# Graph aggregation layer followed by a top-2 mixture-of-experts feed-forward layer

A Trainium2 kernel in raw Bass, and a series of changes to it. Each change is traced through the code, then its result is given.

The kernel normalises `x` into `z_sb`, multiplies it by adjacency chunks streamed through the five-slot `adj_sb` ring, and accumulates one 512-node group at a time in PSUM. Group 0 uses full fp32 chunks; in later groups the first `SPLIT` chunks are split by Scalar and Vector into high and low parts for three `F32R` products. After each group the router picks two experts per node, and Pool scatters the normalised rows into per-expert regions of `dispatched_rows`. A tile table built from the expert counts then drives runtime loops that load weights and rows, run the `up` and `down` products of each tile, and scatter the answers, which are finally gated and added to `x_sb`. Counted semaphores order the engines, and `Steps.after` makes Pool and Vector wait for their own earlier instructions.

## The inputs

The reference program's inputs, by name, type and shape:

~~~text
x: float32 [4096, 128]
adj: float32 [4096, 4096]
L0_gnn_kernel: float32 [128, 128]
L0_gnn_bias: float32 [128]
L0_gnn_beta: float32 [4096]
L0_ffn_Wr: float32 [128, 64]
L0_ffn_br: float32 [64]
L0_ffn_W1: float32 [64, 128, 256]
L0_ffn_b1: float32 [64, 256]
L0_ffn_W2: float32 [64, 256, 128]
L0_ffn_b2: float32 [64, 128]
~~~

## The kernel

This version passes the check below.

~~~python
from contextlib import ExitStack
import numpy as np
import concourse.bass as bass
from concourse import mybir
ALU = mybir.AluOpType
ACT = mybir.ActivationFunctionType
AX_X = mybir.AxisListType.X
F32 = mybir.dt.float32
F32R = mybir.dt.float32r
BF16 = mybir.dt.bfloat16
I32 = mybir.dt.int32
U32 = mybir.dt.uint32
P = 128
N = 4096
D = 128
H = 256
E = 64
K = 2
EPS = 1e-5
HC = H // P
TILES = N // P
GT = 4
NT = 2 * GT
GN = GT * P
GROUPS = N // GN
CJ = 4
CHUNKS = TILES // CJ
ROW = D + 4
ANSWER = D
PAD_DMAS = 8
PAD_RUN = 8
PAD_BLOCKS = P // PAD_RUN // PAD_DMAS
PADS = ((0, 0, 1, 0, 1, 0, 0, 1), (0, 1, 0, 1, 1, 1, 1, 0))
EXPERT_ROWS = N
NO_ANSWER = 1 << 20
SKIP = 1 << 21
B1_COL = H + HC * D
B2_COL = B1_COL + HC
WCOLS = B2_COL + 1
QUAD = 4
SLOTS = 8
SP_SLOTS = 4
BUFS, DEEP = 2, 4
TILE_CAP = N * K // P + E
OCTETS = TILE_CAP // SLOTS
SPLIT = 7
PARTS = 3
RING = 5
BATCHES = ((0, 4), (4, 4), (8, 8), (16, 8), (24, 8))
X_BEFORE = (1, 3, 4, 5)
OUT_CH = 4
OUT_STEPS = TILES // OUT_CH
def batch_of(j):
    return max(b for b, (first, _) in enumerate(BATCHES) if first <= j)
def dve_half(b):
    first, count = BATCHES[b]
    return range(first, first + count // 2)
def act_half(b):
    first, count = BATCHES[b]
    return range(first + count // 2, first + count)
def z_made(j):
    b = batch_of(j)
    earlier = BATCHES[b][0] // 2
    if j in dve_half(b):
        return "dve", earlier + j - dve_half(b)[0] + 1
    return "act", earlier + j - act_half(b)[0] + 1
def chunk_no(g, k):
    return g * CHUNKS + k
def is_split(g, k):
    return g > 0 and k < SPLIT
def split_no(g, k):
    return (g - 1) * SPLIT + k
def chunk_of_split(m):
    return chunk_no(m // SPLIT + 1, m % SPLIT)
def slot_of(g, k):
    return chunk_no(g, k) % RING
def landed(g, k):
    return 16 * (chunk_no(g, k) // RING + 1)
def lone_wait(eng, semaphore, value, passed):
    eng.wait_ge(semaphore, value)
    eng.sem_inc(passed, 1)
class Steps:
    def __init__(self, eng, sem):
        self.eng, self.sem, self.n = eng, sem, 0
    def after(self, instruction):
        instruction.then_inc(self.sem, 1)
        self.n += 1
        self.eng.wait_ge(self.sem, self.n)
def program(nc, x, adj_t, gnn_w, gnn_b, beta, wr, br, w_pack, out):
    rows = nc.dram_tensor("dispatched_rows", [E * EXPERT_ROWS, ROW], F32).ap()
    y_tok = nc.dram_tensor("expert_answers", [N * K, D], F32).ap()
    with ExitStack() as ctx:
        def sb(name, shape, dt=F32):
            return ctx.enter_context(nc.sbuf_tensor(name, shape, dt))
        def sem(name):
            return ctx.enter_context(nc.semaphore(name))
        def psum(name, cols):
            return ctx.enter_context(nc.psum_tensor(name, [P, cols], F32))
        agg_ps = [psum("bank0", 512), psum("bank1", 512)]
        pair = psum("bank_pair23", 1024)
        turn_ps = psum("bank4", 512)
        logit_bank = psum("bank5", 512)
        rank_bank = psum("bank6", 512)
        spare_bank = psum("bank7", 512)
        gnn_ps = pair[:].rearrange("p (b c) -> p b c", b=2)[:, :, 0:2 * (D + 1)].rearrange("p b (t f) -> p b t f", t=2)
        logit_ps = logit_bank[:, 0:GT * E].rearrange("p (t e) -> p t e", t=GT)
        rank_ps = rank_bank[:, 0:GT * E].rearrange("p (t e) -> p t e", t=GT)
        wrow_ps = spare_bank
        xt_ps = [rank_bank, spare_bank]
        up_ps = agg_ps
        down_ps = [pair[:, 0:512], pair[:, 512:1024], turn_ps[:], logit_bank[:]]
        last_ps = pair
        adj_sb = sb("adj_ring", [P, RING, CJ, GN])
        z_hi = sb("z_hi", [P, SPLIT * CJ, D], F32R)
        z_lo = sb("z_lo", [P, SPLIT * CJ, D], F32R)
        high = sb("adj_high", [P, PARTS, CJ, GN], F32R)
        low = sb("adj_low", [P, PARTS, CJ, GN], F32R)
        x_sb = sb("x_sb", [P, TILES, D])
        z_sb = sb("z_sb", [P, TILES, D])
        gnn_w_sb = sb("gnn_w_sb", [P, D])
        gnn_wd = sb("gnn_w_and_degree", [P, D + 1])
        gnn_b_sb = sb("gnn_b_sb", [P, D])
        wr_sb = sb("wr_sb", [P, E])
        br_sb = sb("br_sb", [P, E])
        beta_sb = sb("beta_sb", [P, TILES])
        ident = sb("ident", [P, P])
        last_row = sb("last_row", [P, P])
        before = sb("before", [P, P], BF16)
        ones_b = sb("ones_b", [P, P], BF16)
        ones_f = sb("ones_f", [P, P])
        iota_e = sb("iota_e", [P, E])
        iota_back = sb("iota_back", [P, 1])
        iota_part = sb("iota_part", [P, 1])
        answer_tab = sb("answer_tab", [P, TILES, K])
        eps_sb = sb("eps_sb", [P, 1])
        pad_rows = sb("pad_rows", [P, PAD_RUN * ROW])
        stats = sb("stats", [P, NT, 6])
        mv = sb("mv", [P, NT, 2])
        stats0 = sb("stats0", [P, 2, NT, 6])
        mv0 = sb("mv0", [P, TILES, 2])
        root0 = sb("root0", [P, TILES])
        rstd0 = sb("rstd0", [P, TILES])
        shift0_sb = sb("shift0_sb", [P, TILES])
        std = sb("std", [P, NT])
        rstd = sb("rstd", [P, NT])
        shift = sb("shift", [P, GT])
        zi = sb("zi", [P, GT, D])
        diag = sb("diag", [P, GT, P])
        agg_sb = sb("agg_sb", [P, GN])
        scale = sb("scale", [P, 2, 2])
        payload = sb("payload", [P, 2, GT, K, ROW])
        z1t = sb("z1t", [P, GN])
        logits = sb("logits", [P, GT, E])
        top = sb("top", [P, GT, 8])
        top_i = sb("top_i", [P, GT, 8], U32)
        chosen = sb("chosen", [P, GT, K])
        hot = sb("hot", [P, GT, K, E])
        mask = sb("mask", [P, GT, E], BF16)
        seen = sb("seen", [P, E], BF16)
        more = sb("more", [P, E])
        diff = sb("diff", [P, TILES])
        ex = sb("ex", [P, TILES])
        den = sb("den", [P, TILES])
        gates = sb("gates", [P, TILES, K])
        work = sb("work", [P, GT, K, E])
        rank = sb("rank", [P, GT * K])
        slot = sb("slot", [P, 2, GT * K], I32)
        spare = sb("spare", [P, E])
        cnt_i = sb("cnt_i", [P, E], I32)
        tiles_i = sb("tiles_i", [P, E], I32)
        tiles_f = sb("tiles_f", [P, E])
        upto = sb("upto", [P, E])
        past = sb("past", [P, E])
        lw = sb("lw", [P, E])
        own_spare = sb("own_spare", [P, E])
        in_use, expert, first, latest, wanted, taken_row, start_row, again = (
            sb(name, [P, 1])[:] for name in ("in_use", "expert", "first", "latest", "wanted", "taken_row", "start_row", "again"))
        lst = sb("lst", [P, 2])
        q_i = sb("q_i", [P, 2], I32)
        again_diag = sb("again_diag", [P, P])
        skip_tab = sb("skip_tab", [P, P + 1])
        table = sb("table", [2, P], I32)
        ring = adj_sb[:].rearrange("p k u n -> p (k u n)")
        taken = 0
        def in_ring(cols, pattern, **sizes):
            nonlocal taken
            taken += cols
            assert taken <= RING * CJ * GN
            return ring[:, taken - cols:taken].rearrange(pattern, **sizes)
        w_sb = in_ring(SLOTS * WCOLS, "p (s c) -> p s c", s=SLOTS)
        xin = in_ring(SLOTS * ROW, "p (s c) -> p s c", s=SLOTS)
        xt_sb = sb("xt_sb", [P, 2, P])
        h_sb = in_ring(DEEP * HC * P, "p (b c t) -> p b c t", b=DEEP, c=HC)
        y_sb = in_ring(SLOTS * D, "p (s f) -> p s f", s=SLOTS)
        ans = sb("ans", [P, SLOTS], I32)
        taken = 0
        y_in = in_ring(TILES * K * D, "p (t k f) -> p t k f", t=TILES, k=K)
        x_in = [sem(f"x_in{b}") for b in range(len(BATCHES))]
        params_in = sem("params_in")
        adj_in = [sem(f"adj_in{k}") for k in range(RING)]
        prefilled = sem("prefilled")
        consts = sem("consts")
        ones_ready = sem("ones_ready")
        eps_ready = sem("eps_ready")
        z_ones = sem("z_ones")
        passed = sem("passed")
        pool_own = sem("pool_own")
        dve_own = sem("dve_own")
        var0 = sem("var0")
        std0 = sem("std0")
        shift0 = sem("shift0")
        z_by_dve = sem("z_by_dve")
        z_by_act = sem("z_by_act")
        z_hi_ready = sem("z_hi_ready")
        z_lo_ready = sem("z_lo_ready")
        hi_ready = sem("hi_ready")
        lo_ready = sem("lo_ready")
        bias_zero = sem("bias_zero")
        wrow_done = sem("wrow_done")
        wd_ready = sem("wd_ready")
        chunk_used = sem("chunk_used")
        own_ready = sem("own_ready")
        agg_done = sem("agg_done")
        agg_copied = sem("agg_copied")
        gnn_done = sem("gnn_done")
        var1 = sem("var1")
        std1 = sem("std1")
        shift_ready = sem("shift_ready")
        z1_ready = sem("z1_ready")
        z1_turned = sem("z1_turned")
        z1t_ready = sem("z1t_ready")
        logits_done = sem("logits_done")
        mask_ready = sem("mask_ready")
        seen_ready = sem("seen_ready")
        rank_done = sem("rank_done")
        diff_ready = sem("diff_ready")
        ex_ready = sem("ex_ready")
        slots_ready = sem("slots_ready")
        payload_free = sem("payload_free")
        scattered = sem("scattered")
        total_done = sem("total_done")
        list_ready = sem("list_ready")
        list_turned = sem("list_turned")
        table_ready = sem("table_ready")
        skip_ready = sem("skip_ready")
        tile_in = [sem(f"tile_in{s}") for s in range(SLOTS)]
        x_turned = sem("x_turned")
        xt_ready = sem("xt_ready")
        up_done = sem("up_done")
        h_ready = sem("h_ready")
        down_done = sem("down_done")
        y_ready = sem("y_ready")
        y_out = [sem(f"y_out{s}") for s in range(SLOTS)]
        y_back = [sem(f"y_back{c}") for c in range(OUT_STEPS)]
        gates_done = sem("gates_done")
        scaled = sem("scaled")
        o_ready = sem("o_ready")
        stored = sem("stored")
        def quads_in_use(eng):
            return eng.value_load(table[1:2, 0:1], min_val=TILE_CAP // 2 // QUAD, max_val=TILE_CAP // QUAD)
        def load_starts(engine, first, tiles):
            return nc.values_load_multi_w_load_instructions(
                table[0:1, bass.ds(first, tiles)], engines=[engine], min_val=0, max_val=E * EXPERT_ROWS - P)[1]
        def load_weights(eng, start, s):
            eng.dma_start(w_sb[:, s], w_pack[bass.ds(start // EXPERT_ROWS, 1)].rearrange("a p c -> (a p) c")).then_inc(tile_in[s], 16)
        def load_rows(eng, start, s):
            eng.dma_start(xin[:, s], rows[bass.ds(start, P), :]).then_inc(tile_in[s], 16)
        def load_tile(eng, start, s):
            load_weights(eng, start, s)
            load_rows(eng, start, s)
        def ahead(eng, turn, half, quads, steps):
            start, end = half * QUAD, half * QUAD + QUAD
            alike = end - max(distance for distance, _ in steps)
            def run(tiles, with_next):
                for s in tiles:
                    for distance, step in steps:
                        n = s + distance
                        if n < end or with_next:
                            if n < SLOTS:
                                step(turn, n)
                            else:
                                step(turn + 1, n - SLOTS)
            run(range(start, alike), False)
            if quads is None:
                run(range(alike, end), True)
            else:
                with eng.If(turn * 2 + (half + 1) < quads):
                    run(range(alike, end), True)
                with eng.If(turn * 2 + (half + 1) >= quads):
                    run(range(alike, end), False)
        SP, ACTIVATION = mybir.EngineType.SP, mybir.EngineType.Activation
        def group(g):
            return slice(g * GT, g * GT + GT)
        block = ctx.enter_context(nc.Block())
        @block.sync
        def _(sp):
            x_tiles = x.rearrange("(p t) f -> p t f", p=P)
            def load_x(b):
                first, count = BATCHES[b]
                sp.dma_start(x_sb[:, first:first + count], x_tiles[:, first:first + count]).then_inc(x_in[b], 16)
            load_x(0)
            def load_chunk(g, k):
                before_n = chunk_no(g, k) - RING
                if before_n >= 0:
                    before_g, before_k = before_n // CHUNKS, before_n % CHUNKS
                    if is_split(before_g, before_k):
                        sp.wait_ge(lo_ready, split_no(before_g, before_k) + 1)
                    else:
                        sp.wait_ge(chunk_used, before_n + 1)
                s = slot_of(g, k)
                sp.dma_start(adj_sb[:, s], adj_t[g, k]).then_inc(adj_in[s], 16)
            for k in range(CHUNKS):
                load_chunk(0, k)
                if k < len(X_BEFORE) - 1:
                    for b in range(X_BEFORE[k], X_BEFORE[k + 1]):
                        load_x(b)
                if k == 1:
                    sp.wait_ge(bias_zero, 1)
                    sp.dma_start(gnn_w_sb[:], gnn_w).then_inc(params_in, 16)
                    sp.dma_start(beta_sb[:], beta).then_inc(params_in, 16)
                    sp.dma_start(gnn_b_sb[P - 1:P, :], gnn_b.partition_broadcast(1)).then_inc(params_in, 16)
                    sp.dma_start(wr_sb[:], wr).then_inc(params_in, 16)
                    sp.dma_start(br_sb[:], br.partition_broadcast(P)).then_inc(params_in, 16)
            sp.wait_ge(consts, 1)
            blocks = rows.rearrange("(e s r) c -> e s (r c)", e=E, r=PAD_RUN)
            padded = 0
            for g in range(1, GROUPS):
                for k in range(CHUNKS):
                    load_chunk(g, k)
                    for _ in range(PADS[g - 1][k] if g <= len(PADS) else 0):
                        start = padded // PAD_BLOCKS % 2 * E
                        sp.dma_start(blocks[:, padded:padded + PAD_BLOCKS],
                                     pad_rows[start:start + E, None, :].to_broadcast([E, PAD_BLOCKS, PAD_RUN * ROW])).then_inc(prefilled, 16)
                        padded += PAD_BLOCKS
            assert padded == P // PAD_RUN
            def next_tile(start, turn, s):
                sp.wait_ge(down_done, turn * SLOTS + (s + 1 + DEEP))
                load_tile(sp, start, s)
            sp.wait_ge(table_ready, 1)
            starts = load_starts(SP, 0, SP_SLOTS)
            for s in range(SP_SLOTS):
                load_weights(sp, starts[s], s)
            sp.wait_ge(scattered, 16 * TILES * K)
            for s in range(SP_SLOTS):
                load_rows(sp, starts[s], s)
            quads = quads_in_use(sp)
            with sp.Fori(0, OCTETS - 1) as turn:
                with sp.If(turn * 2 + 2 < quads):
                    starts = load_starts(SP, turn * SLOTS + SLOTS, SP_SLOTS)
                    for s in range(QUAD):
                        next_tile(starts[s], turn, s)
                    with sp.If(turn * 2 + 3 < quads):
                        for s in range(QUAD, SP_SLOTS):
                            next_tile(starts[s], turn, s)
            for s in range(SLOTS):
                sp.wait_ge(y_out[s], ((quads + (1 if s < QUAD else 0)) // 2) * 16)
            answers = y_tok.rearrange("(p t k) f -> p t k f", p=P, k=K)
            for c in range(OUT_STEPS):
                sp.dma_start(y_in[:, c * OUT_CH:(c + 1) * OUT_CH], answers[:, c * OUT_CH:(c + 1) * OUT_CH]).then_inc(y_back[c], 16)
            for c in range(OUT_STEPS):
                sp.wait_ge(o_ready, c + 1)
                sp.dma_start(out.rearrange("(p t) f -> p t f", p=P)[:, c * OUT_CH:(c + 1) * OUT_CH],
                             x_sb[:, c * OUT_CH:(c + 1) * OUT_CH]).then_inc(stored, 16)
            sp.wait_ge(stored, 16 * OUT_STEPS)
        @block.gpsimd
        def _(pool):
            own = Steps(pool, pool_own)
            pool.memset(eps_sb[:], EPS).then_inc(eps_ready, 1)
            pool.memset(ones_b[:], 1.0).then_inc(ones_ready, 1)
            pool.memset(z_sb[:, :, D - 1:D], 1.0).then_inc(z_ones, 1)
            pool.memset(gnn_b_sb[:], 0.0).then_inc(bias_zero, 1)
            pool.memset(ident[:], 0.0)
            pool.memset(last_row[:], 0.0)
            pool.memset(before[:], 0.0)
            pool.memset(ones_f[:], 1.0)
            pool.memset(seen[:], 0.0)
            own.after(pool.memset(payload[:, :, :, :, ANSWER + 1:ROW], 0.0))
            pool.affine_select(out=ident[:], in_=ident[:], compare_op=ALU.not_equal, fill=1.0, base=0,
                               pattern=[[-1, P]], channel_multiplier=1)
            pool.affine_select(out=last_row[:], in_=last_row[:], compare_op=ALU.not_equal, fill=1.0, base=1 - P,
                               pattern=[[0, P]], channel_multiplier=1)
            pool.affine_select(out=before[:], in_=before[:], compare_op=ALU.is_ge, fill=1.0, base=0,
                               pattern=[[-1, P]], channel_multiplier=1)
            pool.iota(iota_e[:], [[1, E]], base=0, channel_multiplier=0, allow_small_or_imprecise_dtypes=True)
            pool.iota(iota_back[:], [[0, 1]], base=-P, channel_multiplier=1, allow_small_or_imprecise_dtypes=True)
            pool.iota(iota_part[:], [[0, 1]], base=0, channel_multiplier=1, allow_small_or_imprecise_dtypes=True)
            pool.iota(answer_tab[:], [[K, TILES], [1, K]], base=0, channel_multiplier=TILES * K,
                      allow_small_or_imprecise_dtypes=True)
            own.after(pool.memset(pad_rows[:], 0.0))
            pool.memset(pad_rows[:].rearrange("p (r c) -> p r c", r=PAD_RUN)[:, :, ANSWER:ANSWER + 1], float(NO_ANSWER))
            own.after(pool.tensor_copy(gnn_wd[:, D:D + 1], last_row[:, 0:1]))
            pool.sem_inc(consts, 1)
            def low_z(g):
                pool.wait_ge(z_hi_ready, g * GT + GT)
                pool.tensor_tensor(z_lo[:, group(g), :], z_sb[:, group(g), :], z_hi[:, group(g), :].bitcast(F32),
                                   ALU.subtract).then_inc(z_lo_ready, 1)
            for g in range(SPLIT):
                low_z(g)
            pool.wait_ge(params_in, 16 * 5)
            def own_rows(g):
                if g > 0:
                    pool.wait_ge(agg_done, g)
                pool.tensor_copy(zi[:], z_sb[:, group(g), :])
                pool.tensor_tensor(diag[:], ident[:, None, :].to_broadcast([P, GT, P]),
                                   beta_sb[:, group(g)].to_broadcast([P, GT, P]), ALU.mult).then_inc(own_ready, 1)
            def dispatch(g):
                b = g % 2
                pool.wait_ge(z1_ready, g + 1)
                pool.tensor_copy(payload[:, b, :, 1, 0:D], payload[:, b, :, 0, 0:D])
                own.after(pool.tensor_copy(payload[:, b, :, :, ANSWER], answer_tab[:, group(g), :]))
                pool.wait_ge(prefilled, 16 * PAD_DMAS)
                pool.wait_ge(slots_ready, g + 1)
                for t in range(GT):
                    for k in range(K):
                        i = t * K + k
                        pool.indirect_dma_start(rows, bass.IndirectOffsetOnAxis(ap=slot[:, b, i:i + 1], axis=0),
                                                payload[:, b, t, k, :], None).then_inc(scattered, 16)
                pool.wait_ge(scattered, (g + 1) * (GT * K * 16))
                pool.sem_inc(payload_free, 1)
            own_rows(0)
            own_rows(1)
            for g in range(GROUPS):
                if g + 2 < GROUPS:
                    own_rows(g + 2)
                dispatch(g)
            pool.wait_ge(table_ready, 1)
            quads = quads_in_use(pool)
            with pool.Fori(0, OCTETS) as turn:
                for half in range(2):
                    with pool.If(turn * 2 + half < quads):
                        for s in range(half * QUAD, half * QUAD + QUAD):
                            lone_wait(pool, y_ready, turn * SLOTS + (s + 1 + DEEP), passed)
                            pool.indirect_dma_start(y_tok, bass.IndirectOffsetOnAxis(ap=ans[:, s:s + 1], axis=0),
                                                    y_sb[:, s, :], None, bounds_check=N * K - 1,
                                                    oob_is_err=False).then_inc(y_out[s], 16)
        @block.scalar
        def _(act):
            act.wait_ge(eps_ready, 1)
            nc.scalar.activation(std[:, 0:1], eps_sb[:], ACT.Sqrt)
            act.wait_ge(z_ones, 1)
            def root_z(b):
                first, count = BATCHES[b]
                act.wait_ge(var0, b + 1)
                nc.scalar.activation(root0[:, first:first + count], mv0[:, first:first + count, 1], ACT.Sqrt,
                                     bias=eps_sb[:]).then_inc(std0, 1)
            def make_z(b):
                act.wait_ge(shift0, b + 1)
                for t in act_half(b):
                    nc.scalar.activation(z_sb[:, t, 0:D - 1], x_sb[:, t, 0:D - 1], ACT.Identity,
                                         bias=shift0_sb[:, t:t + 1], scale=rstd0[:, t:t + 1]).then_inc(z_by_act, 1)
            def high_z(b):
                first, count = BATCHES[b]
                last = min(first + count, SPLIT * CJ)
                act.wait_ge(z_by_act, (first + count) // 2)
                act.wait_ge(z_by_dve, (first + count) // 2)
                nc.scalar.copy(z_hi[:, first:last, :], z_sb[:, first:last, :]).then_inc(z_hi_ready, last - first)
            root_z(0)
            for b in range(len(BATCHES)):
                make_z(b)
                if b + 1 < len(BATCHES):
                    root_z(b + 1)
                high_z(b)
            def round_chunk(g, k):
                if g == GROUPS:
                    return
                act.wait_ge(adj_in[slot_of(g, k)], landed(g, k))
                m = split_no(g, k)
                if m >= PARTS:
                    act.wait_ge(chunk_used, chunk_of_split(m - PARTS) + 1)
                nc.scalar.copy(high[:, m % PARTS], adj_sb[:, slot_of(g, k)]).then_inc(hi_ready, 1)
            def copy_agg(g):
                act.wait_ge(agg_done, g + 1)
                nc.scalar.copy(agg_sb[:], agg_ps[g % 2][:]).then_inc(agg_copied, 1)
            def root(g):
                act.wait_ge(var1, g + 1)
                nc.scalar.activation(std[:, 0:GT], mv[:, 0:GT, 1], ACT.Sqrt, bias=eps_sb[:]).then_inc(std1, 1)
            def normalise(g):
                act.wait_ge(shift_ready, g + 1)
                if g >= 2:
                    act.wait_ge(payload_free, g - 1)
                for t in range(GT):
                    last = nc.scalar.activation(payload[:, g % 2, t, 0, 0:D], x_sb[:, g * GT + t, :], ACT.Identity,
                                                bias=shift[:, t:t + 1], scale=rstd[:, t:t + 1])
                last.then_inc(z1_ready, 1)
            def copy_z1t(g):
                act.wait_ge(z1_turned, g + 1)
                nc.scalar.copy(z1t[:], turn_ps[:]).then_inc(z1t_ready, 1)
            for k in range(PARTS):
                round_chunk(1, k)
            for g in range(1, GROUPS):
                copy_agg(g - 1)
                round_chunk(g, 3)
                root(g - 1)
                round_chunk(g, 4)
                normalise(g - 1)
                round_chunk(g, 5)
                copy_z1t(g - 1)
                round_chunk(g, 6)
                for k in range(PARTS):
                    round_chunk(g + 1, k)
            copy_agg(GROUPS - 1)
            root(GROUPS - 1)
            normalise(GROUPS - 1)
            copy_z1t(GROUPS - 1)
            act.wait_ge(diff_ready, 1)
            nc.scalar.activation(ex[:], diff[:], ACT.Exp).then_inc(ex_ready, 1)
            act.sem_inc(y_ready, DEEP)
            act.wait_ge(table_ready, 1)
            def copy_y(turn, s):
                act.wait_ge(down_done, turn * SLOTS + (s + 1 + DEEP))
                nc.scalar.copy(y_sb[:, s, :], down_ps[s % DEEP][:, 0:D]).then_inc(y_ready, 1)
            starts = load_starts(ACTIVATION, SP_SLOTS, SLOTS - SP_SLOTS)
            act.wait_ge(scattered, 16 * TILES * K)
            for s in range(SP_SLOTS, SLOTS):
                load_tile(act, starts[s - SP_SLOTS], s)
            quads = quads_in_use(act)
            def copy_octet(turn):
                for half in range(2):
                    with act.If(turn * 2 + half < quads):
                        for s in range(half * QUAD, half * QUAD + QUAD):
                            copy_y(turn, s)
            with act.Fori(0, OCTETS - 1) as turn:
                with act.If(turn * 2 + 3 < quads):
                    starts = load_starts(ACTIVATION, turn * SLOTS + (SLOTS + SP_SLOTS), SLOTS - SP_SLOTS)
                    for s in range(SLOTS):
                        copy_y(turn, s)
                        if s >= SP_SLOTS:
                            load_tile(act, starts[s - SP_SLOTS], s)
                with act.If(turn * 2 + 3 >= quads):
                    copy_octet(turn)
            copy_octet(OCTETS - 1)
            act.wait_ge(gates_done, 1)
            for c in range(OUT_STEPS):
                act.wait_ge(y_back[c], 16)
                for t in range(c * OUT_CH, (c + 1) * OUT_CH):
                    last = nc.scalar.activation(y_in[:, t, 1, :], y_in[:, t, 1, :], ACT.Identity, scale=gates[:, t, 1:2])
                last.then_inc(scaled, 1)
        @block.vector
        def _(dve):
            own = Steps(dve, dve_own)
            v = nc.vector
            def spread_x(b):
                first, count = BATCHES[b]
                dve.wait_ge(x_in[b], 16)
                for t in range(count):
                    last = v.bn_stats(stats0[:, b % 2, t, :], x_sb[:, first + t, :])
                own.after(last)
                for t in range(count):
                    last = v.bn_aggr(mv0[:, first + t, :], stats0[:, b % 2, t, :])
                last.then_inc(var0, 1)
            def make_z(b):
                first, count = BATCHES[b]
                tiles = slice(first, first + count)
                dve.wait_ge(std0, b + 1)
                own.after(v.reciprocal(rstd0[:, tiles], root0[:, tiles]))
                v.scalar_tensor_tensor(out=shift0_sb[:, tiles], in0=mv0[:, tiles, 0], scalar=-1.0, in1=rstd0[:, tiles],
                                       op0=ALU.mult, op1=ALU.mult).then_inc(shift0, 1)
                for t in dve_half(b):
                    v.tensor_scalar(z_sb[:, t, 0:D - 1], x_sb[:, t, 0:D - 1], mv0[:, t, 0:1], rstd0[:, t:t + 1],
                                    ALU.subtract, ALU.mult).then_inc(z_by_dve, 1)
            spread_x(0)
            for b in range(len(BATCHES)):
                if b + 1 < len(BATCHES):
                    spread_x(b + 1)
                make_z(b)
            def low_part(g, k):
                if g == GROUPS:
                    return
                m = split_no(g, k)
                dve.wait_ge(hi_ready, m + 1)
                v.tensor_tensor(low[:, m % PARTS], adj_sb[:, slot_of(g, k)], high[:, m % PARTS].bitcast(F32),
                                ALU.subtract).then_inc(lo_ready, 1)
            def residual(g):
                dve.wait_ge(gnn_done, g + 1)
                own.after(v.reciprocal(scale[:], gnn_ps[:, :, :, D]))
                for t in range(GT):
                    last = v.scalar_tensor_tensor(out=x_sb[:, g * GT + t, :], in0=gnn_ps[:, t // 2, t % 2, 0:D],
                                                  scalar=scale[:, t // 2, t % 2:t % 2 + 1], in1=x_sb[:, g * GT + t, :],
                                                  op0=ALU.mult, op1=ALU.add)
                own.after(last)
                for t in range(GT):
                    last = v.bn_stats(stats[:, t, :], x_sb[:, g * GT + t, :])
                own.after(last)
                for t in range(GT):
                    last = v.bn_aggr(mv[:, t, :], stats[:, t, :])
                last.then_inc(var1, 1)
            def shifts(g):
                dve.wait_ge(std1, g + 1)
                own.after(v.reciprocal(rstd[:, 0:GT], std[:, 0:GT]))
                v.scalar_tensor_tensor(out=shift[:], in0=mv[:, 0:GT, 0], scalar=-1.0, in1=rstd[:, 0:GT],
                                       op0=ALU.mult, op1=ALU.mult).then_inc(shift_ready, 1)
            def choose(g):
                dve.wait_ge(logits_done, g + 1)
                own.after(v.tensor_tensor(logits[:], logit_ps, br_sb[:, None, :].to_broadcast([P, GT, E]), ALU.add))
                for t in range(GT):
                    last = v.max(top[:, t, :], logits[:, t, :])
                own.after(last)
                for t in range(GT):
                    last = v.max_index(top_i[:, t, :], top[:, t, :], logits[:, t, :])
                own.after(last)
                differ = v.tensor_tensor(diff[:, group(g)], top[:, :, 1], top[:, :, 0], ALU.subtract)
                if g == GROUPS - 1:
                    differ.then_inc(diff_ready, 1)
                own.after(v.tensor_copy(chosen[:], top_i[:, :, 0:K]))
                own.after(v.tensor_tensor(hot[:].rearrange("p t k e -> p (t k) e"),
                                          iota_e[:, None, :].to_broadcast([P, GT * K, E]),
                                          chosen[:].rearrange("p t k -> p (t k)").to_broadcast([P, GT * K, E]), ALU.is_equal))
                v.tensor_tensor(mask[:], hot[:, :, 0, :], hot[:, :, 1, :], ALU.add).then_inc(mask_ready, 1)
            def place(g):
                dve.wait_ge(mask_ready, g + 1)
                own.after(v.tensor_reduce(more[:], mask[:].rearrange("p t e -> p e t"), AX_X, ALU.add))
                dve.wait_ge(rank_done, g + 1)
                v.tensor_tensor(seen[:], seen[:], more[:], ALU.add).then_inc(seen_ready, 1)
                for k in range(K):
                    last = v.tensor_tensor(work[:, :, k, :], hot[:, :, k, :], rank_ps, ALU.mult)
                own.after(last)
                own.after(v.tensor_reduce(rank[:], work[:].rearrange("p t k e -> p (t k) e"), AX_X, ALU.add))
                v.scalar_tensor_tensor(out=slot[:, g % 2], in0=chosen[:].rearrange("p t k -> p (t k)"), scalar=float(EXPERT_ROWS),
                                       in1=rank[:], op0=ALU.mult, op1=ALU.add).then_inc(slots_ready, 1)
            dve.wait_ge(consts, 1)
            dve.wait_ge(wrow_done, 1)
            own.after(v.tensor_tensor(gnn_wd[:, 0:D], gnn_w_sb[:], wrow_ps[:, 0:D], ALU.subtract))
            v.tensor_tensor(gnn_wd[:, 0:D], gnn_wd[:, 0:D], gnn_b_sb[:], ALU.add).then_inc(wd_ready, 1)
            for k in range(PARTS):
                low_part(1, k)
            for g in range(1, GROUPS):
                residual(g - 1)
                low_part(g, 3)
                shifts(g - 1)
                low_part(g, 4)
                low_part(g, 5)
                low_part(g, 6)
                choose(g - 1)
                low_part(g + 1, 0)
                place(g - 1)
                low_part(g + 1, 1)
                low_part(g + 1, 2)
            residual(GROUPS - 1)
            shifts(GROUPS - 1)
            choose(GROUPS - 1)
            place(GROUPS - 1)
            dve.wait_ge(total_done, 1)
            v.tensor_scalar(spare[:], last_ps[:, 0:E], float(-P), 0.0, ALU.add, ALU.max)
            own.after(v.tensor_scalar(cnt_i[:], last_ps[:, 0:E], float(P - 1), None, ALU.add))
            own.after(v.tensor_scalar(tiles_i[:], cnt_i[:], 7, None, ALU.logical_shift_right))
            own.after(v.tensor_copy(tiles_f[:], tiles_i[:]))
            own.after(v.tensor_tensor_scan(upto[:], tiles_f[:], ones_f[:, 0:E], 0.0, ALU.add, ALU.mult))
            total = upto[:, E - 1:E]
            v.tensor_scalar(past[:], upto[:], iota_part[:], None, ALU.is_le)
            v.scalar_tensor_tensor(out=lw[:], in0=upto[:], scalar=iota_part[:], in1=upto[:], op0=ALU.is_le, op1=ALU.mult)
            v.tensor_tensor(in_use, iota_part[:], total, ALU.is_lt)
            own.after(v.tensor_scalar(q_i[:, 0:1], total, float(QUAD - 1), None, ALU.add))
            v.tensor_scalar(q_i[:, 1:2], q_i[:, 0:1], 2, None, ALU.logical_shift_right)
            own.after(v.tensor_reduce(expert, past[:], AX_X, ALU.add))
            v.tensor_reduce(first, lw[:], AX_X, ALU.max)
            own.after(v.scalar_tensor_tensor(out=own_spare[:], in0=iota_e[:], scalar=expert, in1=spare[:], op0=ALU.is_equal, op1=ALU.mult))
            own.after(v.tensor_reduce(latest, own_spare[:], AX_X, ALU.add))
            own.after(v.tensor_scalar(wanted, iota_part[:], first, float(P), ALU.subtract, ALU.mult))
            own.after(v.tensor_tensor(taken_row, wanted, latest, ALU.min))
            own.after(v.scalar_tensor_tensor(out=start_row, in0=expert, scalar=float(EXPERT_ROWS), in1=taken_row,
                                             op0=ALU.mult, op1=ALU.add))
            v.tensor_tensor(lst[:, 0:1], start_row, in_use, ALU.mult)
            v.tensor_copy(lst[:, 1:2], q_i[:, 1:2])
            own.after(v.tensor_tensor(again, wanted, taken_row, ALU.subtract))
            own.after(v.tensor_scalar(again, again, float(-P), in_use, ALU.add, ALU.mult))
            own.after(v.tensor_scalar(again_diag[:], ident[:], again, None, ALU.mult))
            dve.sem_inc(list_ready, 1)
            dve.wait_ge(list_turned, 1)
            v.tensor_copy(table[:], last_ps[0:2, 0:P]).then_inc(table_ready, 1)
            v.tensor_scalar(skip_tab[:, 0:P], last_ps[:, P:2 * P], iota_back[:], float(SKIP), ALU.is_gt, ALU.mult).then_inc(skip_ready, 1)
            dve.wait_ge(ex_ready, 1)
            own.after(v.tensor_scalar(den[:], ex[:], 1.0, None, ALU.add))
            own.after(v.reciprocal(den[:], den[:]))
            v.tensor_copy(gates[:, :, 0], den[:])
            own.after(v.tensor_tensor(gates[:, :, 1], ex[:], den[:], ALU.mult))
            dve.sem_inc(gates_done, 1)
            dve.wait_ge(skip_ready, 1)
            dve.sem_inc(xt_ready, BUFS)
            dve.sem_inc(h_ready, BUFS)
            quads = quads_in_use(dve)
            def copy_xt(turn, s):
                dve.wait_ge(x_turned, turn * SLOTS + (s + 1 + BUFS))
                dve.wait_ge(up_done, turn * SLOTS + (s + 1))
                v.tensor_copy(xt_sb[:, s % 2, :], xt_ps[s % 2][:, 0:P]).then_inc(xt_ready, 1)
            def relu(turn, s):
                if not isinstance(turn, int) or turn > 0:
                    dve.wait_ge(y_out[s], turn * 16)
                v.tensor_tensor(ans[:, s:s + 1], xin[:, s, ANSWER:ANSWER + 1],
                                skip_tab[:, bass.ds(turn * SLOTS + s, 1)], ALU.add)
                dve.wait_ge(up_done, turn * SLOTS + (s + 1 + BUFS))
                dve.wait_ge(down_done, turn * SLOTS + (s + 1))
                for c in range(HC):
                    last = v.tensor_scalar(h_sb[:, s % DEEP, c, :], up_ps[s % 2][:, c * P:(c + 1) * P],
                                           w_sb[:, s, B1_COL + c:B1_COL + c + 1], 0.0, ALU.add, ALU.max)
                last.then_inc(h_ready, 1)
            steps = [(1, relu), (3, copy_xt)]
            copy_xt(0, 0)
            copy_xt(0, 1)
            relu(0, 0)
            copy_xt(0, 2)
            for half in range(2):
                ahead(dve, 0, half, None, steps)
            with dve.Fori(1, OCTETS) as turn:
                for half in range(2):
                    with dve.If(turn * 2 + half < quads):
                        ahead(dve, turn, half, quads, steps)
            for c in range(OUT_STEPS):
                tiles = range(c * OUT_CH, (c + 1) * OUT_CH)
                dve.wait_ge(y_back[c], 16)
                for t in tiles:
                    last = v.scalar_tensor_tensor(out=x_sb[:, t, :], in0=y_in[:, t, 0, :], scalar=gates[:, t, 0:1],
                                                  in1=x_sb[:, t, :], op0=ALU.mult, op1=ALU.add)
                own.after(last)
                dve.wait_ge(scaled, c + 1)
                xs = x_sb[:, tiles[0]:tiles[-1] + 1, :]
                v.tensor_tensor(xs, xs, y_in[:, tiles[0]:tiles[-1] + 1, 1, :], ALU.add).then_inc(o_ready, 1)
        @block.tensor
        def _(pe):
            mm = nc.tensor.matmul
            def warm(products, where):
                for _ in range(products):
                    mm(where[:, 0:512], ones_b[:], ones_b[:, None, :].to_broadcast([P, GT, P]), start=True, stop=True)
            pe.wait_ge(ones_ready, 1)
            warm(14, spare_bank)
            pe.wait_ge(z_ones, 1)
            def gnn(g):
                if g > 0:
                    pe.wait_ge(seen_ready, g)
                pe.wait_ge(wd_ready, 1)
                pe.wait_ge(agg_copied, g + 1)
                for t in range(GT):
                    last = mm(gnn_ps[:, t // 2, t % 2, :], agg_sb[:, t * P:(t + 1) * P], gnn_wd[:], start=True, stop=True)
                last.then_inc(gnn_done, 1)
            def turn_z1(g):
                pe.wait_ge(z1_ready, g + 1)
                for t in range(GT):
                    last = nc.tensor.transpose(turn_ps[:, t * P:(t + 1) * P], payload[:, g % 2, t, 0, 0:D], ident[:])
                last.then_inc(z1_turned, 1)
            def router(g):
                pe.wait_ge(z1t_ready, g + 1)
                for t in range(GT):
                    last = mm(logit_ps[:, t, :], z1t[:, t * P:(t + 1) * P], wr_sb[:], start=True, stop=True)
                last.then_inc(logits_done, 1)
            def ranks(g):
                pe.wait_ge(mask_ready, g + 1)
                mm(rank_ps, before[:], mask[:], start=True, stop=False)
                mm(rank_ps, ones_b[:], seen[:, None, :].to_broadcast([P, GT, E]), start=False, stop=False)
                for t in range(1, GT):
                    last = mm(rank_ps[:, t:GT, :], ones_b[:], mask[:, t - 1:t, :].to_broadcast([P, GT - t, E]),
                              start=False, stop=(t == GT - 1))
                last.then_inc(rank_done, 1)
            def own_product(g):
                pe.wait_ge(own_ready, g + 1)
                for t in range(GT):
                    last = mm(agg_ps[g % 2][:, t * P:(t + 1) * P], zi[:, t, :], diag[:, t, :], start=False, stop=(t == GT - 1))
                last.then_inc(agg_done, 1)
            def whole_chunk(g, k, step):
                pe.wait_ge(adj_in[slot_of(g, k)], landed(g, k))
                for u in range(CJ):
                    step(k * CJ + u)
                    last = mm(agg_ps[g % 2][:], z_sb[:, k * CJ + u, :], adj_sb[:, slot_of(g, k), u, :],
                              start=(k + u == 0), stop=False)
                last.then_inc(chunk_used, 1)
            def split_chunk(g, k, step):
                m = split_no(g, k)
                pe.wait_ge(hi_ready, m + 1)
                for u in range(CJ):
                    j = k * CJ + u
                    step(j)
                    mm(agg_ps[g % 2][:], z_hi[:, j, :], high[:, m % PARTS, u, :], start=(j == 0), stop=False)
                    mm(agg_ps[g % 2][:], z_lo[:, j, :], high[:, m % PARTS, u, :], start=False, stop=False)
                pe.wait_ge(lo_ready, m + 1)
                for u in range(CJ):
                    last = mm(agg_ps[g % 2][:], z_hi[:, k * CJ + u, :], low[:, m % PARTS, u, :], start=False, stop=False)
                last.then_inc(chunk_used, 1)
            def z_here(j):
                maker, made = z_made(j)
                pe.wait_ge(z_by_dve if maker == "dve" else z_by_act, made)
            for k in range(CHUNKS):
                whole_chunk(0, k, z_here)
                if k == CHUNKS // 2:
                    pe.wait_ge(consts, 1)
                    pe.wait_ge(params_in, 16 * 5)
                    mm(wrow_ps[:, 0:D], last_row[:], gnn_w_sb[:], start=True, stop=True).then_inc(wrow_done, 1)
            own_product(0)
            pe.wait_ge(z_lo_ready, SPLIT * CJ // GT)
            for g in range(1, GROUPS):
                def step(j):
                    if j == 2:
                        gnn(g - 1)
                    if j == 16:
                        turn_z1(g - 1)
                    if j == 20:
                        router(g - 1)
                    if j == 26:
                        ranks(g - 1)
                for k in range(CHUNKS):
                    (split_chunk if is_split(g, k) else whole_chunk)(g, k, step)
                own_product(g)
            gnn(GROUPS - 1)
            turn_z1(GROUPS - 1)
            router(GROUPS - 1)
            ranks(GROUPS - 1)
            pe.wait_ge(seen_ready, GROUPS)
            mm(last_ps[:, 0:E], ones_b[:], seen[:], start=True, stop=True).then_inc(total_done, 1)
            warm(13, turn_ps)
            pe.wait_ge(list_ready, 1)
            nc.tensor.transpose(last_ps[0:2, 0:P], lst[:], ident[:])
            mm(last_ps[:, P:2 * P], ones_f[:], again_diag[:], start=True, stop=True).then_inc(list_turned, 1)
            warm(12, turn_ps)
            pe.wait_ge(table_ready, 1)
            pe.wait_ge(skip_ready, 1)
            pe.sem_inc(x_turned, BUFS)
            pe.sem_inc(up_done, BUFS)
            pe.sem_inc(down_done, DEEP)
            quads = quads_in_use(pe)
            def turn_x(turn, s):
                pe.wait_ge(tile_in[s], turn * 32 + 32)
                pe.wait_ge(xt_ready, turn * SLOTS + (s + 1))
                nc.tensor.transpose(xt_ps[s % 2][:, 0:P], xin[:, s, 0:D], ident[:]).then_inc(x_turned, 1)
            def up(turn, s):
                pe.wait_ge(xt_ready, turn * SLOTS + (s + 1 + BUFS))
                pe.wait_ge(h_ready, turn * SLOTS + (s + 1))
                for c in range(HC):
                    last = mm(up_ps[s % 2][:, c * P:(c + 1) * P], w_sb[:, s, c * P:(c + 1) * P], xt_sb[:, s % 2, :],
                              start=True, stop=True)
                last.then_inc(up_done, 1)
            def down(turn, s):
                pe.wait_ge(y_ready, turn * SLOTS + (s + 1))
                y = down_ps[s % DEEP][:, 0:D]
                mm(y, w_sb[:, s, B2_COL:B2_COL + 1].to_broadcast([P, P]), ident[:], start=True, stop=False)
                pe.wait_ge(h_ready, turn * SLOTS + (s + 1 + BUFS))
                for c in range(HC):
                    last = mm(y, h_sb[:, s % DEEP, c, :], w_sb[:, s, H + c * D:H + (c + 1) * D],
                              start=False, stop=(c == HC - 1))
                last.then_inc(down_done, 1)
            turn_x(0, 0)
            turn_x(0, 1)
            up(0, 0)
            turn_x(0, 2)
            up(0, 1)
            with pe.Fori(0, OCTETS) as turn:
                for half in range(2):
                    with pe.If(turn * 2 + half < quads):
                        ahead(pe, turn, half, quads, [(3, turn_x), (0, down), (2, up)])
def kernel(x, adj, L0_gnn_kernel, L0_gnn_bias, L0_gnn_beta, L0_ffn_Wr, L0_ffn_br, L0_ffn_W1, L0_ffn_b1, L0_ffn_W2, L0_ffn_b2):
    import concourse.bacc as bacc
    from concourse.bass_utils import run_bass_kernel_spmd
    a = np.asarray
    adj_t = a(adj).reshape(P, GROUPS, GT, P, CHUNKS, CJ).transpose(1, 4, 3, 5, 2, 0).reshape(GROUPS, CHUNKS, P, CJ, GN)
    w1 = a(L0_ffn_W1)
    w2 = a(L0_ffn_W2).reshape(E, HC, P, D).transpose(0, 2, 1, 3).reshape(E, P, HC * D)
    b1 = a(L0_ffn_b1).reshape(E, HC, P).transpose(0, 2, 1)
    b2 = a(L0_ffn_b2).reshape(E, P, 1)
    arrays = {
        "x": a(x), "adj_t": adj_t, "gnn_w": a(L0_gnn_kernel), "gnn_b": a(L0_gnn_bias),
        "beta": a(L0_gnn_beta).reshape(P, TILES), "wr": a(L0_ffn_Wr), "br": a(L0_ffn_br),
        "w_pack": np.concatenate([w1, w2, b1, b2], axis=2),
    }
    arrays = {name: np.ascontiguousarray(v) for name, v in arrays.items()}
    nc = bacc.Bacc("TRN2", target_bir_lowering=False, num_devices=1)
    args = [nc.dram_tensor(name, v.shape, mybir.dt.from_np(v.dtype), kind="ExternalInput").ap() for name, v in arrays.items()]
    out = nc.dram_tensor("out", [N, D], F32, kind="ExternalOutput").ap()
    program(nc, *args, out)
    result = run_bass_kernel_spmd(nc, [arrays], core_ids=[0])
    return result.results[0]["out"]
~~~

## The check

Each version is built for the chip and then run in the instruction-level simulator with its race detector on. The run must end, and the outputs must be finite and agree with the reference within bounds. A version can fail by a data race (a PSUM bank conflict among them), a semaphore race, a deadlock, NaN or inf, wrong values, a read of memory that it has not written, or a refusal by the build. The simulator fills memory that was never written with NaN and refuses most reads of bytes that still belong to an earlier tile.

## Change 1, to the kernel above

~~~diff
--- before.py
+++ after.py
@@ -201,8 +201,6 @@
         prefilled = sem("prefilled")
         consts = sem("consts")
         ones_ready = sem("ones_ready")
-        eps_ready = sem("eps_ready")
-        z_ones = sem("z_ones")
         passed = sem("passed")
         pool_own = sem("pool_own")
         dve_own = sem("dve_own")
@@ -365,16 +363,17 @@
         @block.gpsimd
         def _(pool):
             own = Steps(pool, pool_own)
-            pool.memset(eps_sb[:], EPS).then_inc(eps_ready, 1)
             pool.memset(ones_b[:], 1.0).then_inc(ones_ready, 1)
-            pool.memset(z_sb[:, :, D - 1:D], 1.0).then_inc(z_ones, 1)
             pool.memset(gnn_b_sb[:], 0.0).then_inc(bias_zero, 1)
+            pool.memset(pad_rows[:], 0.0)
             pool.memset(ident[:], 0.0)
             pool.memset(last_row[:], 0.0)
             pool.memset(before[:], 0.0)
             pool.memset(ones_f[:], 1.0)
             pool.memset(seen[:], 0.0)
-            own.after(pool.memset(payload[:, :, :, :, ANSWER + 1:ROW], 0.0))
+            pool.memset(eps_sb[:], EPS)
+            own.after(pool.memset(payload[:], 0.0))
+            pool.memset(pad_rows[:].rearrange("p (r c) -> p r c", r=PAD_RUN)[:, :, ANSWER:ANSWER + 1], float(NO_ANSWER))
             pool.affine_select(out=ident[:], in_=ident[:], compare_op=ALU.not_equal, fill=1.0, base=0,
                                pattern=[[-1, P]], channel_multiplier=1)
             pool.affine_select(out=last_row[:], in_=last_row[:], compare_op=ALU.not_equal, fill=1.0, base=1 - P,
@@ -386,8 +385,7 @@
             pool.iota(iota_part[:], [[0, 1]], base=0, channel_multiplier=1, allow_small_or_imprecise_dtypes=True)
             pool.iota(answer_tab[:], [[K, TILES], [1, K]], base=0, channel_multiplier=TILES * K,
                       allow_small_or_imprecise_dtypes=True)
-            own.after(pool.memset(pad_rows[:], 0.0))
-            pool.memset(pad_rows[:].rearrange("p (r c) -> p r c", r=PAD_RUN)[:, :, ANSWER:ANSWER + 1], float(NO_ANSWER))
+            own.after(pool.memset(z_sb[:, :, D - 1:D], 1.0))
             own.after(pool.tensor_copy(gnn_wd[:, D:D + 1], last_row[:, 0:1]))
             pool.sem_inc(consts, 1)
             def low_z(g):
@@ -435,9 +433,7 @@
                                                     oob_is_err=False).then_inc(y_out[s], 16)
         @block.scalar
         def _(act):
-            act.wait_ge(eps_ready, 1)
-            nc.scalar.activation(std[:, 0:1], eps_sb[:], ACT.Sqrt)
-            act.wait_ge(z_ones, 1)
+            act.wait_ge(consts, 1)
             def root_z(b):
                 first, count = BATCHES[b]
                 act.wait_ge(var0, b + 1)
@@ -539,6 +535,7 @@
         def _(dve):
             own = Steps(dve, dve_own)
             v = nc.vector
+            dve.wait_ge(consts, 1)
             def spread_x(b):
                 first, count = BATCHES[b]
                 dve.wait_ge(x_in[b], 16)
@@ -617,7 +614,6 @@
                 own.after(v.tensor_reduce(rank[:], work[:].rearrange("p t k e -> p (t k) e"), AX_X, ALU.add))
                 v.scalar_tensor_tensor(out=slot[:, g % 2], in0=chosen[:].rearrange("p t k -> p (t k)"), scalar=float(EXPERT_ROWS),
                                        in1=rank[:], op0=ALU.mult, op1=ALU.add).then_inc(slots_ready, 1)
-            dve.wait_ge(consts, 1)
             dve.wait_ge(wrow_done, 1)
             own.after(v.tensor_tensor(gnn_wd[:, 0:D], gnn_w_sb[:], wrow_ps[:, 0:D], ALU.subtract))
             v.tensor_tensor(gnn_wd[:, 0:D], gnn_wd[:, 0:D], gnn_b_sb[:], ALU.add).then_inc(wd_ready, 1)
@@ -722,7 +718,7 @@
                     mm(where[:, 0:512], ones_b[:], ones_b[:, None, :].to_broadcast([P, GT, P]), start=True, stop=True)
             pe.wait_ge(ones_ready, 1)
             warm(14, spare_bank)
-            pe.wait_ge(z_ones, 1)
+            pe.wait_ge(consts, 1)
             def gnn(g):
                 if g > 0:
                     pe.wait_ge(seen_ready, g)
@@ -779,7 +775,6 @@
             for k in range(CHUNKS):
                 whole_chunk(0, k, z_here)
                 if k == CHUNKS // 2:
-                    pe.wait_ge(consts, 1)
                     pe.wait_ge(params_in, 16 * 5)
                     mm(wrow_ps[:, 0:D], last_row[:], gnn_w_sb[:], start=True, stop=True).then_inc(wrow_done, 1)
             own_product(0)
~~~

The change drops `eps_ready` and `z_ones`, reorders Pool's setup, clears all of `payload`, and has Scalar, Vector and Tensor wait on `consts` near their starts. Two things are to be checked: whether the `pad_rows` answer column ends at `NO_ANSWER` before the pad DMAs read it, and whether `consts` rises only after `eps_sb` and column `D - 1` of `z_sb` are written.

Pool zeroes `pad_rows` ahead of `own.after(pool.memset(payload[:], 0.0))`, which holds Pool until that memset completes. The Trainium skill's page "TensorE: Matmul & The Clock Gate" states that GPSIMD is strict FIFO per Q7 core, so by then every core has finished its share of the zeroing. The `float(NO_ANSWER)` memset issues after that wait and is the last write to `pad_rows`. Two more `own.after` steps separate it from `pool.sem_inc(consts, 1)`, and SP passes `sp.wait_ge(consts, 1)` before its eight pad DMAs. They read `NO_ANSWER`.

`eps_sb` is set before the awaited `payload` memset, and the memset of `z_sb[:, :, D - 1:D]` is itself awaited by `own.after`. Both precede the increment. Scalar's `root_z` and `high_z` and Tensor's `whole_chunk` run behind `consts` at 1, and Pool's `low_z` and `own_rows` follow its own waits. Up to the increment Pool waits only for `pool_own` at 1, 2 and 3, which its own instructions raise, so the earlier waits close no circle.

Verdict: it passes the check.

Result: the version passed the check.

## Change 2, to the kernel above

~~~diff
--- before.py
+++ after.py
@@ -617,7 +617,6 @@
                 own.after(v.tensor_reduce(rank[:], work[:].rearrange("p t k e -> p (t k) e"), AX_X, ALU.add))
                 v.scalar_tensor_tensor(out=slot[:, g % 2], in0=chosen[:].rearrange("p t k -> p (t k)"), scalar=float(EXPERT_ROWS),
                                        in1=rank[:], op0=ALU.mult, op1=ALU.add).then_inc(slots_ready, 1)
-            dve.wait_ge(consts, 1)
             dve.wait_ge(wrow_done, 1)
             own.after(v.tensor_tensor(gnn_wd[:, 0:D], gnn_w_sb[:], wrow_ps[:, 0:D], ALU.subtract))
             v.tensor_tensor(gnn_wd[:, 0:D], gnn_wd[:, 0:D], gnn_b_sb[:], ALU.add).then_inc(wd_ready, 1)
~~~

The change removes the Vector engine's own wait on `consts` ahead of its `wrow_done` wait. Two things are to be checked: whether `wrow_done` can rise only after the Tensor engine has passed its own `consts` wait, and whether every Vector access to Pool-made constants such as `iota_e`, `seen`, `ident` and `ones_f` comes after the `wrow_done` wait.

Tensor raises `wrow_done` once, by `.then_inc(wrow_done, 1)` on the matmul into `wrow_ps[:, 0:D]`. At chunk `CHUNKS // 2` that matmul stands behind `pe.wait_ge(consts, 1)` and the `params_in` wait. Pool executes `pool.sem_inc(consts, 1)` only after `own.after` has seen the copy into `gnn_wd[:, D:D + 1]` complete. Each Q7 core takes Pool instructions in order, so completion of that copy on all eight cores means the whole setup before it is done. `wrow_done` at 1 therefore implies `consts` at 1 and finished constants.

Before its `wrow_done` wait Vector runs `spread_x` and `make_z`, which touch `x_sb`, `stats0`, `mv0`, `root0`, `rstd0`, `shift0_sb` and columns `0:D - 1` of `z_sb`. Pool's ones lie in column `D - 1`, outside that range. `iota_e` is read in `choose`, `seen` in `place`, `ones_f` in the scan, `ident` in `again_diag`, and `iota_part` and `iota_back` in the table work. All of these follow `dve.wait_ge(wrow_done, 1)` in Vector's program, so the ordering passes through Tensor.

Verdict: it passes the check.

Result: the version passed the check.

## Change 3, on top of change 1

~~~diff
--- before.py
+++ after.py
@@ -385,7 +385,8 @@
             pool.iota(iota_part[:], [[0, 1]], base=0, channel_multiplier=1, allow_small_or_imprecise_dtypes=True)
             pool.iota(answer_tab[:], [[K, TILES], [1, K]], base=0, channel_multiplier=TILES * K,
                       allow_small_or_imprecise_dtypes=True)
-            own.after(pool.memset(z_sb[:, :, D - 1:D], 1.0))
+            own.after(pool.memset(pad_rows[:], 0.0))
+            pool.memset(pad_rows[:].rearrange("p (r c) -> p r c", r=PAD_RUN)[:, :, ANSWER:ANSWER + 1], float(NO_ANSWER))
             own.after(pool.tensor_copy(gnn_wd[:, D:D + 1], last_row[:, 0:1]))
             pool.sem_inc(consts, 1)
             def low_z(g):
~~~

The change replaces Pool's memset of column `D - 1` of `z_sb` with a second zeroing of `pad_rows` and a second write of its answer column. Two things are to be checked: whether the `pad_rows` answer column holds `NO_ANSWER` when the pad DMAs read it, and whether column `D - 1` of `z_sb` is written before `high_z`, `own_rows` and `whole_chunk` read it.

In the version it starts from, Pool waits for `pool_own` at 1 after the `payload` memset, then writes `float(NO_ANSWER)` to eight columns of `pad_rows`. That write carries no increment. Three `affine_select` and four `iota` instructions follow without a wait. The added `pool.memset(pad_rows[:], 0.0)` then covers all 1,056 columns, the eight included, and the wait that its `own.after` adds comes behind it. No wait stands between the two overlapping writes, which the detector counts as a data race.

The Trainium skill's page "GPSIMD Engine Reference" gives each core its own 16 partitions and in-order work, so on a chip this pair would likely land correctly; the detector's rule is what breaks. The second `NO_ANSWER` write follows an awaited step, so the pad DMAs would read it.

Both `make_z` functions write only `0:D - 1` of `z_sb`, while `high_z`, `own_rows` and `whole_chunk` read column `D - 1`. It is now unwritten, a second fault. Those readers run after `pool.sem_inc(consts, 1)`, and the racing writes precede it, so the race is met first.

Verdict: it fails with a data race.

Result: the version failed with a data race.

~~~text
RaceCondition: Single-core race (core 0)
WRITE(pad_rows) without proper synchronization with prior op WRITE(pad_rows) which is Pool instruction #15, but this WRITE is only synchronized with Pool instructions through #14.
Prior Instruction I-471 :  PL Memset wait:S[pool_own]>=1 out=[dt.float32@pad_rows_set+128:[[1056, 128], [132, 8]]] mode=Const constant=1233125376 
Current Instruction I-485 :  PL Memset out=[dt.float32@pad_rows_set:[[1056, 128], [1, 1056]]] mode=Const constant=0  update:S[pool_own]++1
~~~
